# Rework of the image-0 prologue: how statistics and the first projection steps of image 1 are interleaved with the projection of image 0

A Trainium2 kernel in Tile, reviewed for correctness before it was run.

## The reference

~~~python
import numpy as np
import jax
import jax.numpy as jnp
def _softmax(x, axis=-1):
    return jax.nn.softmax(x, axis=axis)
def _gelu(x):
    return jax.nn.gelu(x, approximate=True)
def _silu(x):
    return jax.nn.silu(x)
def _sigmoid(x):
    return jax.nn.sigmoid(x)
def _layernorm(x, axis=-1, eps=1e-5):
    m = jnp.mean(x, axis=axis, keepdims=True)
    v = jnp.var(x, axis=axis, keepdims=True)
    return (x - m) / jnp.sqrt(v + eps)
def _scatter_add(tgt, idx, src, axis=0):
    return tgt.at[idx].add(src)
def _segment_sum(src, seg, n):
    return jax.ops.segment_sum(src, seg, n)
kernel_name = 'mk_conv_preact_d2_conv_nchw512_53fb84'
def setup_inputs(seed: int = 0):
    np.random.seed(seed)
    _w = jnp.asarray
    def _rec_inputs():
        import jax
        import jax.numpy as jnp
        _gk = jax.random.key(seed)
        x = -0.0003929 + 0.9999 * jax.random.normal(jax.random.fold_in(_gk, 1), (8, 512, 64, 64), jnp.float32)
        return x
    x = _rec_inputs()
    def _L0_conv_setup():
        import jax, jax.numpy as jnp
        import numpy as np
        HEADS = 8
        OFFSET_GROUPS = 8
        DIM_HEAD = 64
        DOWNSAMPLE = 4
        OFFSET_SCALE = 4.0
        def grid_sample_bilinear(img, grid):
            N, C, H, W = img.shape
            gx = ((grid[..., 0] + 1.0) * W - 1.0) * 0.5
            gy = ((grid[..., 1] + 1.0) * H - 1.0) * 0.5
            x0 = jnp.floor(gx)
            y0 = jnp.floor(gy)
            x1 = x0 + 1.0
            y1 = y0 + 1.0
            wx1 = gx - x0
            wx0 = 1.0 - wx1
            wy1 = gy - y0
            wy0 = 1.0 - wy1
            img_flat = img.reshape(N, C, H * W)
            def gather(yi, xi):
                valid = (yi >= 0) & (yi <= H - 1) & (xi >= 0) & (xi <= W - 1)
                yc = jnp.clip(yi, 0, H - 1).astype(jnp.int32)
                xc = jnp.clip(xi, 0, W - 1).astype(jnp.int32)
                idx = (yc * W + xc).reshape(N, 1, -1)
                vals = jnp.take_along_axis(img_flat, idx, axis=2)
                return vals * valid.reshape(N, 1, -1).astype(img.dtype)
            out = gather(y0, x0) * (wy0 * wx0).reshape(N, 1, -1) + gather(y0, x1) * (wy0 * wx1).reshape(N, 1, -1) + gather(y1, x0) * (wy1 * wx0).reshape(N, 1, -1) + gather(y1, x1) * (wy1 * wx1).reshape(N, 1, -1)
            return out.reshape(N, C, grid.shape[1], grid.shape[2])
        key = jax.random.key(seed)
        ks = jax.random.split(key, 6)
        b, dim, h, w = (8, 512, 64, 64)
        inner = DIM_HEAD * HEADS
        odim = inner // OFFSET_GROUPS
        return {'x': jax.random.normal(ks[0], (b, dim, h, w), jnp.float32), 'w_q': jax.random.normal(ks[1], (inner, dim), jnp.float32) * 0.02, 'w_off1': jax.random.normal(ks[2], (odim,), jnp.float32) * 0.02, 'b_off1': jnp.zeros((odim,), jnp.float32), 'w_off2': jax.random.normal(ks[3], (2, odim), jnp.float32) * 0.02, 'w_kv': jax.random.normal(ks[4], (2 * inner, inner), jnp.float32) * 0.02, 'w_out': jax.random.normal(ks[5], (dim, inner), jnp.float32) * 0.02, 'b_out': jnp.zeros((dim,), jnp.float32)}
    _L0_conv_all = _L0_conv_setup()
    _L0_conv_in = {k: v for k, v in _L0_conv_all.items() if k in ('w_q', 'w_off1', 'b_off1', 'w_off2', 'w_kv', 'w_out', 'b_out', )}
    del _L0_conv_all
    def _L1_conv_setup():
        import jax, jax.numpy as jnp
        import numpy as np
        from jax import lax
        C = 32
        IN_SIZE = 32
        OUT_SIZE = 256
        def conv1x1(x, w, b):
            return jnp.einsum('bchw,oc->bohw', x, w) + b[None, :, None, None]
        def depthwise_conv(x, w, b):
            k = jnp.transpose(w, (2, 3, 1, 0))
            y = lax.conv_general_dilated(x, k, window_strides=(2, 2), padding=((1, 1), (1, 1)), dimension_numbers=('NCHW', 'HWIO', 'NCHW'), feature_group_count=C)
            return y + b[None, :, None, None]
        def depthwise_deconv(x, w, b):
            wf = w[:, :, ::-1, ::-1]
            k = jnp.transpose(wf, (2, 3, 1, 0))
            y = lax.conv_general_dilated(x, k, window_strides=(1, 1), padding=((1, 2), (1, 2)), lhs_dilation=(2, 2), dimension_numbers=('NCHW', 'HWIO', 'NCHW'), feature_group_count=C)
            return y + b[None, :, None, None]
        key = jax.random.key(seed)
        ks = jax.random.split(key, 14)
        s = 0.05
        return {'x': jax.random.normal(ks[0], (16, 512, 64, 64), jnp.float32), 'conv_w': jax.random.normal(ks[1], (C, 512), jnp.float32) * s, 'conv_b': jax.random.normal(ks[2], (C,), jnp.float32) * s, 'dw_w': jax.random.normal(ks[3], (C, 1, 3, 3), jnp.float32) * s, 'dw_b': jax.random.normal(ks[4], (C,), jnp.float32) * s, 'fc1_w': jax.random.normal(ks[5], (OUT_SIZE, IN_SIZE * IN_SIZE), jnp.float32) * s, 'fc1_b': jax.random.normal(ks[6], (OUT_SIZE,), jnp.float32) * s, 'fc2_w': jax.random.normal(ks[7], (IN_SIZE * IN_SIZE, OUT_SIZE), jnp.float32) * s, 'fc2_b': jax.random.normal(ks[8], (IN_SIZE * IN_SIZE,), jnp.float32) * s, 'de_w': jax.random.normal(ks[9], (C, 1, 3, 3), jnp.float32) * s, 'de_b': jax.random.normal(ks[10], (C,), jnp.float32) * s, 'out_w': jax.random.normal(ks[11], (512, C), jnp.float32) * s, 'out_b': jax.random.normal(ks[12], (512,), jnp.float32) * s}
    _L1_conv_all = _L1_conv_setup()
    _L1_conv_in = {k: v for k, v in _L1_conv_all.items() if k in ('conv_w', 'conv_b', 'dw_w', 'dw_b', 'fc1_w', 'fc1_b', 'fc2_w', 'fc2_b', 'de_w', 'de_b', 'out_w', 'out_b', )}
    del _L1_conv_all
    return {
        "x": x,
        "L0_conv_w_q": _L0_conv_in["w_q"],
        "L0_conv_w_off1": _L0_conv_in["w_off1"],
        "L0_conv_b_off1": _L0_conv_in["b_off1"],
        "L0_conv_w_off2": _L0_conv_in["w_off2"],
        "L0_conv_w_kv": _L0_conv_in["w_kv"],
        "L0_conv_w_out": _L0_conv_in["w_out"],
        "L0_conv_b_out": _L0_conv_in["b_out"],
        "L1_conv_conv_w": _L1_conv_in["conv_w"],
        "L1_conv_conv_b": _L1_conv_in["conv_b"],
        "L1_conv_dw_w": _L1_conv_in["dw_w"],
        "L1_conv_dw_b": _L1_conv_in["dw_b"],
        "L1_conv_fc1_w": _L1_conv_in["fc1_w"],
        "L1_conv_fc1_b": _L1_conv_in["fc1_b"],
        "L1_conv_fc2_w": _L1_conv_in["fc2_w"],
        "L1_conv_fc2_b": _L1_conv_in["fc2_b"],
        "L1_conv_de_w": _L1_conv_in["de_w"],
        "L1_conv_de_b": _L1_conv_in["de_b"],
        "L1_conv_out_w": _L1_conv_in["out_w"],
        "L1_conv_out_b": _L1_conv_in["out_b"],
    }
def reference(x, L0_conv_w_q, L0_conv_w_off1, L0_conv_b_off1, L0_conv_w_off2, L0_conv_w_kv, L0_conv_w_out, L0_conv_b_out, L1_conv_conv_w, L1_conv_conv_b, L1_conv_dw_w, L1_conv_dw_b, L1_conv_fc1_w, L1_conv_fc1_b, L1_conv_fc2_w, L1_conv_fc2_b, L1_conv_de_w, L1_conv_de_b, L1_conv_out_w, L1_conv_out_b):
    import jax
    import jax.numpy as jnp
    def _L0_conv_ref(x, w_q, w_off1, b_off1, w_off2, w_kv, w_out, b_out):
        import jax, jax.numpy as jnp
        import numpy as np
        HEADS = 8
        OFFSET_GROUPS = 8
        DIM_HEAD = 64
        DOWNSAMPLE = 4
        OFFSET_SCALE = 4.0
        def grid_sample_bilinear(img, grid):
            N, C, H, W = img.shape
            gx = ((grid[..., 0] + 1.0) * W - 1.0) * 0.5
            gy = ((grid[..., 1] + 1.0) * H - 1.0) * 0.5
            x0 = jnp.floor(gx)
            y0 = jnp.floor(gy)
            x1 = x0 + 1.0
            y1 = y0 + 1.0
            wx1 = gx - x0
            wx0 = 1.0 - wx1
            wy1 = gy - y0
            wy0 = 1.0 - wy1
            img_flat = img.reshape(N, C, H * W)
            def gather(yi, xi):
                valid = (yi >= 0) & (yi <= H - 1) & (xi >= 0) & (xi <= W - 1)
                yc = jnp.clip(yi, 0, H - 1).astype(jnp.int32)
                xc = jnp.clip(xi, 0, W - 1).astype(jnp.int32)
                idx = (yc * W + xc).reshape(N, 1, -1)
                vals = jnp.take_along_axis(img_flat, idx, axis=2)
                return vals * valid.reshape(N, 1, -1).astype(img.dtype)
            out = gather(y0, x0) * (wy0 * wx0).reshape(N, 1, -1) + gather(y0, x1) * (wy0 * wx1).reshape(N, 1, -1) + gather(y1, x0) * (wy1 * wx0).reshape(N, 1, -1) + gather(y1, x1) * (wy1 * wx1).reshape(N, 1, -1)
            return out.reshape(N, C, grid.shape[1], grid.shape[2])
        b, dim, h, w = x.shape
        g = OFFSET_GROUPS
        inner = DIM_HEAD * HEADS
        scale = DIM_HEAD ** (-0.5)
        q = jnp.einsum('oc,bchw->bohw', w_q, x)
        oi = q.reshape(b * g, inner // g, h, w)
        t = oi[:, :, ::DOWNSAMPLE, ::DOWNSAMPLE] * w_off1[None, :, None, None] + b_off1[None, :, None, None]
        t = jax.nn.gelu(t, approximate=False)
        off = jnp.einsum('oc,bchw->bohw', w_off2, t)
        off = jnp.tanh(off) * OFFSET_SCALE
        gh, gw = off.shape[-2:]
        gy, gx = jnp.meshgrid(jnp.arange(gh, dtype=x.dtype), jnp.arange(gw, dtype=x.dtype), indexing='ij')
        vg_h = gy[None] + off[:, 0]
        vg_w = gx[None] + off[:, 1]
        vg_h = 2.0 * vg_h / max(gh - 1, 1) - 1.0
        vg_w = 2.0 * vg_w / max(gw - 1, 1) - 1.0
        vgrid = jnp.stack((vg_h, vg_w), axis=-1)
        kv_feats = grid_sample_bilinear(oi, vgrid)
        kv_feats = kv_feats.reshape(b, inner, gh, gw)
        kv = jnp.einsum('oc,bchw->bohw', w_kv, kv_feats)
        k, v = jnp.split(kv, 2, axis=1)
        def to_tokens(t):
            bb, c, hh, ww = t.shape
            return t.reshape(bb, HEADS, DIM_HEAD, hh * ww).transpose(0, 1, 3, 2)
        qh = to_tokens(q * scale)
        kh = to_tokens(k)
        vh = to_tokens(v)
        sim = jnp.einsum('bhid,bhjd->bhij', qh, kh)
        attn = jax.nn.softmax(sim, axis=-1)
        out = jnp.einsum('bhij,bhjd->bhid', attn, vh)
        out = out.transpose(0, 1, 3, 2).reshape(b, inner, h, w)
        return jnp.einsum('oc,bchw->bohw', w_out, out) + b_out[None, :, None, None]
    def _L1_conv_ref(x, conv_w, conv_b, dw_w, dw_b, fc1_w, fc1_b, fc2_w, fc2_b, de_w, de_b, out_w, out_b):
        import jax, jax.numpy as jnp
        import numpy as np
        from jax import lax
        C = 32
        IN_SIZE = 32
        OUT_SIZE = 256
        def conv1x1(x, w, b):
            return jnp.einsum('bchw,oc->bohw', x, w) + b[None, :, None, None]
        def depthwise_conv(x, w, b):
            k = jnp.transpose(w, (2, 3, 1, 0))
            y = lax.conv_general_dilated(x, k, window_strides=(2, 2), padding=((1, 1), (1, 1)), dimension_numbers=('NCHW', 'HWIO', 'NCHW'), feature_group_count=C)
            return y + b[None, :, None, None]
        def depthwise_deconv(x, w, b):
            wf = w[:, :, ::-1, ::-1]
            k = jnp.transpose(wf, (2, 3, 1, 0))
            y = lax.conv_general_dilated(x, k, window_strides=(1, 1), padding=((1, 2), (1, 2)), lhs_dilation=(2, 2), dimension_numbers=('NCHW', 'HWIO', 'NCHW'), feature_group_count=C)
            return y + b[None, :, None, None]
        y = conv1x1(x, conv_w, conv_b)
        y = depthwise_conv(y, dw_w, dw_b)
        B = y.shape[0]
        y = y.reshape(B, C, IN_SIZE * IN_SIZE)
        y = jnp.einsum('bcn,on->bco', y, fc1_w) + fc1_b
        y = jnp.einsum('bco,no->bcn', y, fc2_w) + fc2_b
        y = y.reshape(B, C, IN_SIZE, IN_SIZE)
        y = depthwise_deconv(y, de_w, de_b)
        y = conv1x1(y, out_w, out_b)
        return y
    def _gn(v, G=32, eps=1e-5):
        B_, C_, H_, W_ = v.shape
        g = v.reshape(B_, G, C_ // G, H_, W_)
        m = jnp.mean(g, axis=(2, 3, 4), keepdims=True)
        s = jnp.var(g, axis=(2, 3, 4), keepdims=True)
        return ((g - m) / jnp.sqrt(s + eps)).reshape(v.shape)
    def _ln_c(v, eps=1e-6):
        m = jnp.mean(v, axis=1, keepdims=True)
        s = jnp.var(v, axis=1, keepdims=True)
        return (v - m) / jnp.sqrt(s + eps)
    def _ln_t(v, eps=1e-5):
        m = jnp.mean(v, axis=-1, keepdims=True)
        s = jnp.var(v, axis=-1, keepdims=True)
        return (v - m) / jnp.sqrt(s + eps)
    def _to_tokens(v):
        B_, C_, H_, W_ = v.shape
        return v.reshape(B_, C_, H_ * W_).transpose(0, 2, 1)
    def _from_tokens(t, like):
        B_, C_, H_, W_ = like.shape
        return t.transpose(0, 2, 1).reshape(B_, C_, H_, W_)
    x = x + _L0_conv_ref(_gn(x), L0_conv_w_q, L0_conv_w_off1, L0_conv_b_off1, L0_conv_w_off2, L0_conv_w_kv, L0_conv_w_out, L0_conv_b_out)
    x = x + _L1_conv_ref(_gn(x), L1_conv_conv_w, L1_conv_conv_b, L1_conv_dw_w, L1_conv_dw_b, L1_conv_fc1_w, L1_conv_fc1_b, L1_conv_fc2_w, L1_conv_fc2_b, L1_conv_de_w, L1_conv_de_b, L1_conv_out_w, L1_conv_out_b)
    return x
~~~

## The kernel before

This version deadlocked:

~~~text
DeadlockException: Deadlock detected!
Tile gs0_1_563 (needed by I-564, InstTensorCopy from kernel.py::135) is waiting for a slot of tag 'gs0' of pool 'small' (bufs=1); all of that tag's slots are held by gs0_0_188.
If the tiles on a line above must be live at the same time, raise bufs= for their tag or give some of them another tag.
  line 919, in kernel: with tile.TileContext(nc) as tc:
~~~

~~~python
from contextlib import ExitStack
from itertools import chain, islice
import concourse.bass as bass
import concourse.tile as tile
from concourse import mybir
from concourse._compat import with_exitstack
from concourse.masks import make_identity
F32 = mybir.dt.float32
I32 = mybir.dt.int32
AF = mybir.ActivationFunctionType
ALU = mybir.AluOpType
AX = mybir.AxisListType
PSUM = bass.MemoryType.PSUM
DRAM = bass.MemoryType.DRAM
P = 128
B = 8
C = 512
NCC = C // P
HW = 64
N = HW * HW
TP = 512
NT = N // TP
NQ = TP // P
HEADS = 8
DH = 64
NK = 256
SCALE = 0.125
OFF_SCALE = 4.0
CB = 32
ROWS = 16
NB = NK + 32
EPS = 1e-5
V_WOFF1, V_BOFF1, V_BOUT, V_CONVB = 0, 1, 2, 6
V_DWW, V_DWB, V_DEW, V_DEB, V_OUTB, V_FC1B, V_OFF2 = 7, 16, 17, 26, 27, 31, 33
V_N = 37
K_GRP, K_BASE, K_GRPNO = 0, 128, 160
K_N = 176
LOGIT_MAX = 60.0
@with_exitstack
def kernel_body(
    ctx: ExitStack,
    tc: tile.TileContext,
    x: bass.AP,
    w_qT: bass.AP,
    w_kvT: bass.AP,
    w_outT: bass.AP,
    conv_wT: bass.AP,
    fc1_wT: bass.AP,
    fc2_wT: bass.AP,
    fc2_bias: bass.AP,
    out_wT: bass.AP,
    vecs: bass.AP,
    consts: bass.AP,
    out: bass.AP,
):
    nc = tc.nc
    xs = x.rearrange("b (cc p) n -> b p cc n", p=P)
    outs = out.rearrange("b (cc p) n -> b p cc n", p=P)
    cpool = ctx.enter_context(tc.tile_pool(name="cpool", bufs=1))
    esp = ctx.enter_context(tc.tile_pool(name="esp", bufs=4))
    t2 = ctx.enter_context(tc.tile_pool(name="t2", bufs=2))
    gp = ctx.enter_context(tc.tile_pool(name="gp", bufs=2))
    small = ctx.enter_context(tc.tile_pool(name="small", bufs=1))
    ps_s = ctx.enter_context(tc.tile_pool(name="ps_s", bufs=2, space=PSUM))
    ps_a = ctx.enter_context(tc.tile_pool(name="ps_a", bufs=1, space=PSUM))
    ps_mm = ctx.enter_context(tc.tile_pool(name="ps_mm", bufs=2, space=PSUM))
    dpool = ctx.enter_context(tc.tile_pool(name="dpool", bufs=2, space=DRAM))
    regions = [cpool.tile([P, NCC, N], F32, name=f"image{j}") for j in range(2)]
    spares = [cpool.tile([P, NCC, TP], F32, name=f"spare{j}") for j in range(2)]
    wbuf = cpool.tile([P, NCC, TP], F32, name="wbuf")
    wflat = wbuf.rearrange("p a n -> p (a n)")
    wout = cpool.tile([P, NCC, C], F32, name="wout")
    kt = cpool.tile([P, NCC, NK], F32, name="kt")
    vt = cpool.tile([P, 2, C], F32, name="vt")
    convw = cpool.tile([P, NCC, CB], F32, name="convw")
    outw = cpool.tile([P, C], F32, name="outw")
    fc2b = cpool.tile([P, NB], F32, name="fc2b")
    place = {b: b for b in range(B)}
    region = {b: b % 2 for b in range(B)}
    def spot(b, k):
        j = region[b]
        k %= NT + 1
        return spares[j] if k == NT else regions[j][:, :, k * TP : (k + 1) * TP]
    def x_tile(b, t):
        return spot(b, t + 1)
    def q_tile(b, t):
        return spot(b, t)
    def out_tile(b, t):
        return spot(b, t - 1)
    ident = cpool.tile([P, P], F32, name="ident")
    make_identity(nc, ident)
    cst = cpool.tile([P, K_N], F32, name="cst")
    nc.sync.dma_start(cst, consts)
    vec = cpool.tile([P, V_N], F32, name="vec")
    nc.sync.dma_start(vec, vecs)
    nhalf = cpool.tile([P, NCC], F32, name="nhalf")
    nc.vector.memset(nhalf, -0.5)
    sel = cpool.tile([P, NCC, DH], F32, name="sel")
    nc.vector.memset(sel, 0.0)
    for hp in range(NCC):
        nc.vector.memset(sel[:, hp, hp::NCC], 1.0)
    fold = cpool.tile([P, CB], F32, name="fold")
    nc.vector.tensor_add(fold, ident[:, 0:CB], ident[:, CB : 2 * CB])
    for j in range(2, 4):
        nc.vector.tensor_add(fold, fold, ident[:, j * CB : (j + 1) * CB])
    bounds = cpool.tile([P, B, NCC], F32, name="bounds")
    def load_wq():
        nc.sync.dma_start(wbuf, w_qT.rearrange("(cc p) o -> p cc o", p=P))
    def load_wkv(part):
        wv = w_kvT.rearrange("(cc p) o -> p cc o", p=P)
        nc.sync.dma_start(wbuf, wv[:, :, part * C : (part + 1) * C])
    def load_weights_late():
        nc.sync.dma_start(wout, w_outT.rearrange("(cc p) o -> p cc o", p=P))
        nc.sync.dma_start(convw, conv_wT.rearrange("(cc p) o -> p cc o", p=P))
        nc.sync.dma_start(outw, out_wT)
        nc.sync.dma_start(fc2b, fc2_bias)
    def col(k, n=1):
        return vec[:, k : k + n]
    def drain(*gens):
        for gen in gens:
            for _ in gen:
                pass
    def new_stats(which, b):
        return small.tile([P, NCC, NT, 6], F32, tag=f"st{which}", name=f"st{which}_{b}")
    def group_stats(st, which, b):
        nm = f"{which}_{b}"
        mv = small.tile([P, NCC, 2], F32, tag="mv", name=f"mv{nm}")
        for cc in range(NCC):
            nc.vector.bn_aggr(mv[:, cc, :], st[:, cc].rearrange("p t s -> p (t s)"))
        mean, var = mv[:, :, 0], mv[:, :, 1]
        yield None
        gps = ps_mm.tile([P, TP], F32, tag="mm", name=f"gps{nm}")
        nc.tensor.matmul(gps[:, :NCC], cst[:, K_GRP : K_GRP + P], mean, start=True, stop=True)
        gs = small.tile([P, 2, NCC], F32, tag=f"gs{which}", name=f"gs{nm}")
        nc.vector.tensor_copy(gs[:, 0], gps[:, :NCC])
        dv = small.tile([P, NCC], F32, tag="dv", name=f"dv{nm}")
        nc.vector.tensor_sub(dv, mean, gs[:, 0])
        nc.vector.tensor_mul(dv, dv, dv)
        nc.vector.tensor_add(dv, dv, var)
        yield None
        gps2 = ps_mm.tile([P, TP], F32, tag="mm", name=f"gpsb{nm}")
        nc.tensor.matmul(gps2[:, :NCC], cst[:, K_GRP : K_GRP + P], dv, start=True, stop=True)
        ve = small.tile([P, NCC], F32, tag="ve", name=f"ve{nm}")
        nc.vector.tensor_scalar_add(ve, gps2[:, :NCC], EPS)
        nc.gpsimd.tensor_tensor(gs[:, 1], ve, nhalf, ALU.pow)
        yield None
        return gs
    both_pools = ((t2, "t2"), (gp, "g"))
    def load_x(b, order=range(NT)):
        for t in order:
            nc.sync.dma_start(x_tile(b, t), xs[place[b]][:, :, t * TP : (t + 1) * TP])
    def norm_x(b, st, order=range(NT)):
        for t in order:
            for cc in range(NCC):
                nc.vector.bn_stats(st[:, cc, t, :], x_tile(b, t)[:, cc, :])
                yield None
    def project_q(b, st, mq, qd, pools):
        gs = yield from group_stats(st, 0, b)
        qd_px = qd.rearrange("(g h p j) d -> h p g (j d)", g=HEADS, p=P, j=2)
        def normalise(t):
            xt = x_tile(b, t)
            for cc in range(NCC):
                (nc.vector if b == t == 0 else nc.gpsimd).tensor_scalar(
                    xt[:, cc, :],
                    xt[:, cc, :],
                    gs[:, 0, cc : cc + 1],
                    gs[:, 1, cc : cc + 1],
                    ALU.subtract,
                    ALU.mult,
                )
        def by_pixel(t, k, bank=(ps_a, "pa")):
            h, ch = divmod(k, 2)
            px = q_tile(b, t)[:, :, 2 * P * h : 2 * P * (h + 1)].rearrange(
                "p c (n j) -> p c j n", j=2
            )
            pt = bank[0].tile([P, 2, 2 * P], F32, tag=bank[1], name=f"pqt_{b}_{t}_{k}")
            for j in range(2):
                for i in range(2):
                    nc.tensor.transpose(
                        pt[:, j, i * P : (i + 1) * P], px[:, 2 * ch + i, j, :], ident
                    )
            pool, tag = pools[k % len(pools)]
            qr = pool.tile([P, C], F32, tag=tag, name=f"qr_{b}_{t}_{k}")
            qr_out = qr.rearrange("p (g j d) -> p j g d", j=2, d=DH)
            qr_in = pt.rearrange("p j (g d) -> p j g d", d=DH)
            if k % 2:
                nc.vector.tensor_copy(qr_out, qr_in)
            else:
                nc.scalar.copy(qr_out, qr_in)
            nc.sync.dma_start(
                qd_px[2 * t + h, :, 4 * ch : 4 * ch + 4, :],
                qr.rearrange("p (g m) -> p g m", g=4),
            )
        normalise(0)
        yield None
        for t in range(NT):
            xt, qt = x_tile(b, t), q_tile(b, t)
            if t + 1 < NT:
                normalise(t + 1)
            for oc in range(NCC):
                pq = ps_mm.tile([P, TP], F32, tag="mm", name=f"pq_{b}_{t}_{oc}")
                for cc in range(NCC):
                    nc.tensor.matmul(
                        pq,
                        wbuf[:, cc, oc * P : (oc + 1) * P],
                        xt[:, cc, :],
                        start=(cc == 0),
                        stop=(cc == NCC - 1),
                    )
                nc.scalar.copy(qt[:, oc, :], pq)
                yield 4
                if t:
                    by_pixel(t - 1, oc)
                    yield 0.64
            if mq is not None:
                nc.vector.tensor_reduce(
                    mq[:, t, :], qt, axis=AX.X, op=ALU.max, apply_absolute_value=True
                )
        for q in range(NQ):
            by_pixel(NT - 1, q, ((ps_a, "pa"), (ps_mm, "mm"))[q % 2])
            yield 0.64
            if q % 2:
                yield None
    def sample(b, qd):
        while phase[0] == 0:
            yield None
        flat = spares[region[b]].rearrange("p a n -> p (a n)")
        qs = flat[:, : NCC * NK].rearrange("p (c k) -> p c k", c=NCC)
        feats = flat[:, NCC * NK :].rearrange("p (c k) -> p c k", c=NCC)
        for cc in range(NCC):
            grid = regions[region[b]][:, cc, :].rearrange("p (i r j k) -> p i r j k", i=16, r=4, k=4)
            nc.scalar.activation(
                qs[:, cc, :].rearrange("p (i j) -> p i j", i=16),
                grid[:, :, 0, :, 0],
                AF.Gelu,
                bias=col(V_BOFF1),
                scale=col(V_WOFF1),
            )
        yield None
        po = ps_mm.tile([P, TP], F32, tag="mm", name=f"po_{b}")
        for h in range(2):
            for hp in range(NCC):
                k = h * 16 + hp * 4
                nc.tensor.matmul(
                    po[:, k : k + 4],
                    qs[:, hp, h * P : (h + 1) * P],
                    col(V_OFF2, 4),
                    start=True,
                    stop=True,
                )
        pos = small.tile([P, 32], F32, tag="pos", name=f"pos_{b}")
        nc.scalar.activation(pos, po[:, :32], AF.Tanh)
        yield None
        nc.vector.scalar_tensor_tensor(
            pos, pos, OFF_SCALE, cst[:, K_BASE : K_BASE + 32], ALU.mult, ALU.add
        )
        nc.vector.tensor_scalar(pos, pos, 2.0 / 15.0, -1.0, ALU.mult, ALU.add)
        nc.vector.tensor_scalar(pos, pos, 1.0, float(HW), ALU.add, ALU.mult)
        nc.vector.tensor_scalar(pos, pos, -1.0, 0.5, ALU.add, ALU.mult)
        ci = small.tile([P, 32], I32, tag="ci", name=f"ci_{b}")
        nc.vector.tensor_copy(ci, pos)
        lo = small.tile([P, 32], F32, tag="lo", name=f"lo_{b}")
        wgt = small.tile([P, 2, 32], F32, tag="wgt", name=f"wgt_{b}")
        nc.vector.tensor_copy(lo, ci)
        nc.vector.tensor_tensor(wgt[:, 0, :], lo, pos, ALU.is_gt)
        nc.vector.tensor_sub(lo, lo, wgt[:, 0, :])
        nc.vector.tensor_scalar(lo, lo, 0.0, float(HW - 2), ALU.max, ALU.min)
        nc.vector.tensor_sub(wgt[:, 0, :], pos, lo)
        nc.vector.tensor_scalar_add(wgt[:, 1, :], wgt[:, 0, :], -1.0)
        nc.vector.scalar_tensor_tensor(wgt, wgt, -1.0, wgt, ALU.mult, ALU.max)
        nc.vector.tensor_scalar(wgt, wgt, -1.0, 1.0, ALU.mult, ALU.add)
        nc.vector.tensor_scalar_max(wgt, wgt, 0.0)
        lov = lo.rearrange("p (hg a) -> p hg a", a=2)
        wgtv = wgt.rearrange("p k (hg a) -> p k hg a", a=2)
        rowf = small.tile([P, 2, 16], F32, tag="rowf", name=f"rowf_{b}")
        wt = small.tile([P, 2, 16, 2], F32, tag="wt", name=f"wt_{b}")
        nc.vector.scalar_tensor_tensor(
            rowf[:, 0, :], cst[:, K_GRPNO : K_GRPNO + 16], float(N), lov[:, :, 0], ALU.mult, ALU.add
        )
        nc.vector.scalar_tensor_tensor(
            rowf[:, 0, :], lov[:, :, 1], float(HW), rowf[:, 0, :], ALU.mult, ALU.add
        )
        nc.vector.tensor_scalar_add(rowf[:, 1, :], rowf[:, 0, :], float(HW))
        for ky in range(2):
            for kx in range(2):
                nc.vector.tensor_mul(wt[:, ky, :, kx], wgtv[:, ky, :, 1], wgtv[:, kx, :, 0])
        row = small.tile([P, 2, 16], I32, tag="row", name=f"row_{b}")
        nc.vector.tensor_copy(row, rowf)
        held = []
        acc = [flat[:, h * C : (h + 1) * C].rearrange("p (g d) -> p g d", d=DH) for h in range(2)]
        def weigh(h, half, ky, g):
            i = h * HEADS + 4 * half
            w = wt[:, ky, i : i + 4, :].unsqueeze(3).to_broadcast([P, 4, 2, DH])
            a = acc[h][:, 4 * half : 4 * half + 4, :]
            nc.vector.tensor_mul(g, g, w)
            if ky == 0:
                nc.vector.tensor_add(a, g[:, :, 0, :], g[:, :, 1, :])
            else:
                nc.vector.tensor_add(a, a, g[:, :, 0, :])
                nc.vector.tensor_add(a, a, g[:, :, 1, :])
        def to_channels(h):
            pt = ps_mm.tile([P, TP], F32, tag="mm", name=f"pf_{b}_{h}")
            for cc in range(NCC):
                nc.tensor.transpose(
                    pt[:, cc * P : (cc + 1) * P],
                    acc[h][:, 2 * cc : 2 * cc + 2, :].rearrange("p g d -> p (g d)"),
                    ident,
                )
            nc.scalar.copy(
                feats[:, :, h * P : (h + 1) * P], pt.rearrange("p (c k) -> p c k", c=NCC)
            )
        steps = [(h, half, ky) for h in range(2) for half in range(2) for ky in range(2)]
        for n in range(len(steps) + 3):
            if n >= 3 and n % 4 == 2:
                to_channels((n - 3) // 4)
            if 2 <= n < len(steps) + 2:
                weigh(*steps[n - 2], held.pop(0))
            if n < len(steps):
                h, half, ky = steps[n]
                g = gp.tile([P, 4, 2, DH], F32, tag="g", name=f"g_{b}_{n}")
                for i in range(4):
                    k = h * HEADS + 4 * half + i
                    nc.gpsimd.indirect_dma_start(
                        g[:, i, :, :].rearrange("p j d -> p (j d)"),
                        None,
                        qd[:, :],
                        bass.IndirectOffsetOnAxis(ap=row[:, ky, k : k + 1], axis=0),
                    )
                held.append(g)
            yield None
            if n % 2:
                yield None
    def feats_of(b):
        flat = spares[region[b]].rearrange("p a n -> p (a n)")
        return flat[:, NCC * NK :].rearrange("p (c k) -> p c k", c=NCC)
    def project_k(b, mq, w=None):
        feats = feats_of(b)
        for oc in range(NCC):
            pk = ps_mm.tile([P, TP], F32, tag="mm", name=f"pk_{b}_{oc}")
            for cc in range(NCC):
                nc.tensor.matmul(
                    pk[:, :NK],
                    (w[cc // 2][:, cc % 2] if w else wbuf[:, cc])[:, oc * P : (oc + 1) * P],
                    feats[:, cc, :],
                    start=(cc == 0),
                    stop=(cc == NCC - 1),
                )
            nc.scalar.mul(kt[:, oc, :], pk[:, :NK], SCALE)
        if w is None:
            load_wkv(1)
        if mq is not None:
            mk = small.tile([P, 2, NCC], F32, tag="mk", name=f"mk_{b}")
            nc.vector.tensor_reduce(
                mk[:, 0, :], kt, axis=AX.X, op=ALU.max, apply_absolute_value=True
            )
            nc.vector.tensor_reduce(
                mk[:, 1, :], mq.rearrange("p t c -> p c t"), axis=AX.X, op=ALU.max
            )
            nc.vector.tensor_mul(bounds[:, b, :], mk[:, 0, :], mk[:, 1, :])
    def project_v(b, w=None):
        feats = feats_of(b)
        for h in range(2):
            pv = ps_mm.tile([P, TP], F32, tag="mm", name=f"pv_{b}_{h}")
            for cc in range(NCC):
                nc.tensor.matmul(
                    pv,
                    feats[:, cc, h * P : (h + 1) * P],
                    w[cc // 2][:, cc % 2] if w else wbuf[:, cc, :],
                    start=(cc == 0),
                    stop=(cc == NCC - 1),
                )
            nc.scalar.copy(vt[:, h, :], pv)
    exps, sums = {}, {}
    def logits(b, t, hp):
        qt = q_tile(b, t)
        es = exps[b, t, hp] = []
        for kc in range(2):
            ps = ps_s.tile([P, 2, TP], F32, tag="s", name=f"ps_{b}_{t}_{hp}_{kc}")
            for a in range(2):
                r = DH * a
                nc.tensor.matmul(
                    ps[:, a, :],
                    kt[r : r + DH, hp, kc * P : (kc + 1) * P],
                    qt[r : r + DH, hp, :],
                    start=True,
                    stop=True,
                )
            e = esp.tile([P, 2, TP], F32, tag="es", name=f"es_{b}_{t}_{hp}_{kc}")
            nc.scalar.activation(e, ps, AF.Exp)
            es.append(e)
    def weighted_values(b, t, hp):
        es = exps.pop((b, t, hp))
        pa = ps_a.tile([P, TP], F32, tag="pa", name=f"pa_{b}_{t}_{hp}")
        for kc in range(2):
            for a in range(2):
                hd = 2 * hp + a
                nc.tensor.matmul(
                    pa[a * DH : (a + 1) * DH, :],
                    vt[:, kc, hd * DH : (hd + 1) * DH],
                    es[kc][:, a, :],
                    start=(kc == 0),
                    stop=(kc == 1),
                )
        nc.scalar.copy(q_tile(b, t)[:, hp, :], pa)
        sums[b, t, hp] = es
    def add_exps(b, t, hp):
        es = sums[b, t, hp]
        nc.vector.tensor_add(es[0], es[0], es[1])
    denominators, unscaled = {}, []
    def sum_exps(b, t, hp):
        e = sums.pop((b, t, hp))[0]
        if hp == 0:
            denominators[b, t] = ps_a.tile([P, TP], F32, tag="pn", name=f"pn_{b}_{t}")
        pn = denominators[b, t]
        for a in range(2):
            nc.tensor.matmul(
                pn[a * DH : (a + 1) * DH, :],
                sel[:, hp, :],
                e[:, a, :],
                start=(hp == 0),
                stop=(hp == NCC - 1),
            )
        if hp == NCC - 1:
            rn = small.tile([P, TP], F32, tag="rn", name=f"rn_{b}_{t}")
            nc.vector.reciprocal(rn, denominators.pop((b, t)))
            unscaled.extend((b, t, k, rn) for k in range(NCC))
    def scale_two():
        for _ in range(min(2, len(unscaled))):
            b, t, hp, rn = unscaled.pop(0)
            rb = small.tile([P, TP], F32, tag="rb", name=f"rb_{b}_{t}_{hp}")
            nc.vector.stream_shuffle(rb, rn, [hp] * 32)
            ao = q_tile(b, t)[:, hp, :]
            nc.vector.tensor_mul(ao, ao, rb)
    def load_residual(b, t, oc):
        nc.sync.dma_start(
            out_tile(b, t)[:, oc, :], xs[place[b]][:, oc, t * TP : (t + 1) * TP]
        )
    def project_out(b, t, oc, st):
        ao, xt = q_tile(b, t), out_tile(b, t)
        pp = ps_mm.tile([P, TP], F32, tag="mm", name=f"pp_{b}_{t}_{oc}")
        for hp in range(NCC):
            nc.tensor.matmul(
                pp,
                wout[:, hp, oc * P : (oc + 1) * P],
                ao[:, hp, :],
                start=(hp == 0),
                stop=(hp == NCC - 1),
            )
        nc.vector.scalar_tensor_tensor(
            xt[:, oc, :], pp, col(V_BOUT + oc), xt[:, oc, :], ALU.add, ALU.add
        )
        nc.vector.bn_stats(st[:, oc, t, :], xt[:, oc, :])
    def store(b, t):
        nc.sync.dma_start(outs[place[b]][:, :, t * TP : (t + 1) * TP], out_tile(b, t))
    def attention_max(b, t):
        qt = q_tile(b, t)
        for hp in range(NCC):
            pa = ps_a.tile([P, TP], F32, tag="pa", name=f"pa_{b}_{t}_{hp}")
            for a in range(2):
                hd, r = 2 * hp + a, DH * a
                nm = f"{b}_{t}_{hd}"
                ps = ps_s.tile([P, NQ, NK], F32, tag="s", name=f"ps_{nm}")
                for q in range(NQ):
                    nc.tensor.matmul(
                        ps[:, q, :],
                        qt[r : r + DH, hp, q * P : (q + 1) * P],
                        kt[r : r + DH, hp, :],
                        start=True,
                        stop=True,
                    )
                sm = small.tile([P, 2, NQ], F32, tag="sm", name=f"sm_{nm}")
                nc.vector.tensor_reduce(sm[:, 0, :], ps, axis=AX.X, op=ALU.max, negate=True)
                es = esp.tile([P, NQ, NK], F32, tag="es", name=f"es_{nm}")
                for q in range(NQ):
                    nc.scalar.activation(
                        es[:, q, :],
                        ps[:, q, :],
                        AF.Exp,
                        bias=sm[:, 0, q : q + 1],
                        accum_out=sm[:, 1, q : q + 1],
                    )
                nc.vector.reciprocal(sm[:, 1, :], sm[:, 1, :])
                nc.vector.tensor_mul(es, es, sm[:, 1, :].unsqueeze(2).to_broadcast([P, NQ, NK]))
                for kc in range(2):
                    pt = ps_mm.tile([P, TP], F32, tag="mm", name=f"pe_{nm}_{kc}")
                    for q in range(NQ):
                        nc.tensor.transpose(
                            pt[:, q * P : (q + 1) * P], es[:, q, kc * P : (kc + 1) * P], ident
                        )
                    et = t2.tile([P, TP], F32, tag="t2", name=f"et_{nm}_{kc}")
                    nc.vector.tensor_copy(et, pt)
                    nc.tensor.matmul(
                        pa[r : r + DH, :],
                        vt[:, kc, hd * DH : (hd + 1) * DH],
                        et,
                        start=(kc == 0),
                        stop=(kc == 1),
                    )
            nc.scalar.copy(qt[:, hp, :], pa)
    def layer1(b, st, add, banks, place, v):
        w2 = {}
        for half in range(2):
            for oc, (pool, tag) in enumerate(both_pools):
                w2[half, oc] = pool.tile([P, 2 * NK], F32, tag=tag, name=f"w2_{b}_{half}_{oc}")
                nc.sync.dma_start(
                    w2[half, oc],
                    fc2_wT[oc * P : (oc + 1) * P, half * 2 * NK : (half + 1) * 2 * NK],
                )
        gs = yield from group_stats(st, 1, b)
        cw = small.tile([P, NCC, CB], F32, tag="cw", name=f"cw_{b}")
        nc.vector.tensor_mul(cw, convw, gs[:, 1].unsqueeze(2).to_broadcast([P, NCC, CB]))
        yield None
        py = [ps_mm.tile([P, TP], F32, tag="mm", name=f"py_{b}_{h}") for h in range(2)]
        for h in range(2):
            for cc in range(NCC):
                for rb in range(4):
                    nc.tensor.matmul(
                        py[h][rb * CB : (rb + 1) * CB, :],
                        cw[:, cc, :],
                        out_tile(b, 2 * rb + h)[:, cc, :],
                        start=(cc == 0),
                        stop=(cc == NCC - 1),
                    )
        y = wflat[:, : (ROWS + 1) * (HW + 1)].rearrange("p (r c) -> p r c", c=HW + 1)
        nc.vector.memset(y[:, :, 0:1], 0.0)
        nc.vector.memset(y[0:CB, 0:1, :], 0.0)
        for h in range(2):
            nc.scalar.copy(
                y[:, 1 + 8 * h : 9 + 8 * h, 1:], py[h].rearrange("p (r c) -> p r c", c=HW)
            )
        pb = ps_mm.tile([P, TP], F32, tag="mm", name=f"pb_{b}")
        for cc in range(NCC):
            for rb in range(4):
                nc.tensor.matmul(
                    pb[rb * CB : (rb + 1) * CB, 0:1],
                    cw[:, cc, :],
                    gs[:, 0, cc : cc + 1],
                    start=(cc == 0),
                    stop=(cc == NCC - 1),
                )
        yb = small.tile([P, 1], F32, tag="yb", name=f"yb_{b}")
        nc.vector.tensor_sub(yb, col(V_CONVB), pb[:, 0:1])
        nc.vector.tensor_scalar_add(y[:, 1:, 1:], y[:, 1:, 1:], yb)
        for rb in range(1, 4):
            nc.vector.tensor_copy(
                y[rb * CB : (rb + 1) * CB, 0, 1:], y[(rb - 1) * CB : rb * CB, ROWS, 1:]
            )
        w1 = [place[:, rb, :].rearrange("p (h o) -> p h o", h=2) for rb in range(4)]
        f1 = fc1_wT.rearrange("(k p) o -> p k o", p=P)
        for rb in range(4):
            nc.sync.dma_start(w1[rb], f1[:, 2 * rb : 2 * rb + 2, :])
        yield None
        o = (ROWS + 1) * (HW + 1)
        z = wflat[:, o : o + NK]
        z3 = z.rearrange("p (i j) -> p i j", j=32)
        for k in range(9):
            ki, kj = divmod(k, 3)
            yk = y[:, ki : ki + 15 : 2, kj : kj + 63 : 2]
            w = col(V_DWW + k)
            if k == 0:
                nc.vector.tensor_scalar(z3, yk, w, col(V_DWB), ALU.mult, ALU.add)
            else:
                nc.vector.scalar_tensor_tensor(z3, yk, w, z3, ALU.mult, ALU.add)
        yield None
        pz = ps_mm.tile([P, TP], F32, tag="mm", name=f"pz_{b}")
        for h in range(2):
            nc.tensor.transpose(pz[:, h * P : (h + 1) * P], z[:, h * P : (h + 1) * P], ident)
        o += NK
        zT = wflat[:, o : o + 2 * P].rearrange("p (h c) -> p h c", h=2)
        nc.vector.tensor_copy(zT, pz[:, : 2 * P].rearrange("p (h c) -> p h c", h=2))
        yield None
        ph = ps_mm.tile([P, TP], F32, tag="mm", name=f"ph_{b}")
        for k in range(8):
            rb, h = divmod(k, 2)
            j = k % 4
            nc.tensor.matmul(
                ph[j * CB : (j + 1) * CB, : 2 * P],
                zT[:, h, rb * CB : (rb + 1) * CB],
                w1[rb][:, h, :],
                start=(k < 4),
                stop=(k >= 4),
            )
        parts4 = z
        nc.scalar.copy(parts4, ph[:, : 2 * P])
        yield None
        pt = ps_mm.tile([P, TP], F32, tag="mm", name=f"pht_{b}")
        for oc in range(2):
            nc.tensor.matmul(
                pt[:, oc * CB : (oc + 1) * CB],
                parts4[:, oc * P : (oc + 1) * P],
                fold,
                start=True,
                stop=True,
            )
        hT = small.tile([P, 2, CB], F32, tag="hT", name=f"hT_{b}")
        for oc in range(2):
            nc.vector.tensor_scalar_add(
                hT[:, oc, :], pt[:, oc * CB : (oc + 1) * CB], col(V_FC1B + oc)
            )
        yield None
        pu = ps_mm.tile([P, TP], F32, tag="mm", name=f"pu_{b}")
        for n0, n, rbs in ((0, NK, 4), (NK, 32, 3)):
            for oc in range(2):
                for rb in range(rbs):
                    half, c0 = divmod(rb * NK + n0, 2 * NK)
                    nc.tensor.matmul(
                        pu[rb * CB : (rb + 1) * CB, n0 : n0 + n],
                        hT[:, oc, :],
                        w2[half, oc][:, c0 : c0 + n],
                        start=(oc == 0),
                        stop=(oc == 1),
                    )
        o += 2 * P
        u = wflat[:, o : o + 9 * 33].rearrange("p (i j) -> p i j", j=33)
        nc.vector.memset(u[:, :, 32:33], 0.0)
        nc.vector.memset(u[3 * CB :, 8:9, :], 0.0)
        for r, n in ((slice(0, 3 * CB), 9), (slice(3 * CB, P), 8)):
            nc.vector.tensor_tensor(
                u[r, :n, 0:32],
                pu[r, : n * 32].rearrange("p (i j) -> p i j", j=32),
                fc2b[r, : n * 32].rearrange("p (i j) -> p i j", j=32),
                ALU.add,
            )
        for h in range(2):
            for a in range(2):
                for c in range(2):
                    vk = v[:, h, :].rearrange("p (r c) -> p r c", c=HW)[:, a::2, c::2]
                    taps = [
                        (3 * wr + wc, dr, dc)
                        for wr, dr in (((2, 0), (0, 1)) if a else ((1, 0),))
                        for wc, dc in (((2, 0), (0, 1)) if c else ((1, 0),))
                    ]
                    for n, (k, dr, dc) in enumerate(taps):
                        uk = u[:, 4 * h + dr : 4 * h + dr + 4, dc : dc + 32]
                        w = col(V_DEW + k)
                        if n == 0:
                            nc.vector.tensor_scalar(vk, uk, w, col(V_DEB), ALU.mult, ALU.add)
                        else:
                            nc.vector.scalar_tensor_tensor(vk, uk, w, vk, ALU.mult, ALU.add)
            yield None
        products = [(h, oc, rb) for h in range(2) for oc in range(NCC) for rb in range(4)]
        while products:
            done = []
            for po in banks(f"po1_{b}_{len(products)}"):
                if not products:
                    break
                h, oc, rb = products.pop(0)
                nc.tensor.matmul(
                    po,
                    outw[rb * CB : (rb + 1) * CB, oc * P : (oc + 1) * P],
                    v[rb * CB : (rb + 1) * CB, h, :],
                    start=True,
                    stop=True,
                )
                done.append((2 * rb + h, oc, po))
            for t, oc, po in done:
                add(b, t, oc, po)
            yield None
    def few_banks(name):
        for i in range(2 + phase[0]):
            pool, tag = ((ps_mm, "mm"), (ps_a, "pa"))[i == 0]
            yield pool.tile([P, TP], F32, tag=tag, name=f"{name}_{i}")
    def all_banks(name):
        for i in range(2):
            ps = ps_s.tile([P, 2, TP], F32, tag="s", name=f"{name}_{i}")
            for a in range(2):
                yield ps[:, a, :]
    def layer1_last(b, st, other):
        odd = iter((k, cc) for k in range(1, NT) for cc in range(NCC))
        def add(b, t, oc, po):
            xt = out_tile(b, t)[:, oc, :]
            o = outs[place[b]][:, oc, t * TP : (t + 1) * TP]
            if oc % 2:
                k, cc = next(odd)
                part = spot(other, k)[:, cc, :]
                nc.scalar.activation(part, po, AF.Identity, bias=col(V_OUTB + oc))
                nc.gpsimd.dma_start(o, part, accum_op=ALU.add)
            else:
                nc.vector.scalar_tensor_tensor(xt, po, col(V_OUTB + oc), xt, ALU.add, ALU.add)
                nc.sync.dma_start(o, xt)
        return layer1(b, st, add, all_banks, spot(other, 0), wbuf[:, 0:2, :])
    def store_odd(b, t):
        for oc in range(1, NCC, 2):
            nc.sync.dma_start(
                outs[place[b]][:, oc, t * TP : (t + 1) * TP], out_tile(b, t)[:, oc, :]
            )
    parts = {}
    def add_in_dram(b, t, oc, po):
        k = parts[b] = parts.get(b, -1) + 1
        if k % 3 < 2:
            pool, tag = both_pools[k % 3]
            part = pool.tile([P, TP], F32, tag=tag, name=f"part_{b}_{t}_{oc}")
        else:
            part = spot(b, 0)[:, 2 + k // 3 % 2, :]
        nc.scalar.activation(part, po, AF.Identity, bias=col(V_OUTB + oc))
        nc.gpsimd.dma_start(
            outs[place[b]][:, oc, t * TP : (t + 1) * TP], part, accum_op=ALU.add
        )
    ROUNDS = NT * NCC
    phase = [1]
    LAG = NCC + 1
    names = [(b, t, hp) for b in range(B) for t in range(NT) for hp in range(NCC)]
    st1s, mqs = {}, {}
    def next_image(b):
        n = b + 1
        if b:
            free = spot(b - 1, 0)
            first = layer1(
                b - 1, st1s.pop(b - 1), add_in_dram, few_banks, free, free[:, 0:2, :]
            )
            other = iter(())
            if n < B:
                st = new_stats(0, n)
                blocks = norm_x(n, st)
                other = ready_q(n, st)
            first_load, first_block = 6, 10
            started = False
            loads = {first_load + 3 * t // 2: t for t in range(NT)}
            slot = 0
            while first:
                if next(first, "end") == "end":
                    first = None
                if n < B:
                    if slot in loads:
                        load_x(n, (loads[slot],))
                    if slot == max(loads) + 1:
                        load_wq()
                    if slot >= first_block and phase[0]:
                        for _ in range(5):
                            if blocks and next(blocks, "end") == "end":
                                blocks = None
                    if blocks is None and (first is None or not started):
                        next(other)
                        started = True
                slot += 1
                yield None
            yield from other
        if n < B:
            yield from sample(n, qds[n])
    qds = {}
    def ready_q(n, st):
        qds[n] = dpool.tile([N * HEADS, DH], F32, tag="qd", name=f"qd_{n}")
        mqs[n] = small.tile([P, NT, NCC], F32, tag=f"mq{n % 2}", name=f"mq_{n}")
        yield from project_q(n, st, mqs[n], qds[n], both_pools if n > 1 else both_pools[:1])
        if n:
            load_wkv(0)
    with tc.manual_schedule():
        load_x(0)
        load_wq()
        load_x(1)
        wkv = [
            [esp.tile([P, 2, C], F32, tag="es", name=f"wkv_{i}_{j}") for j in range(2)]
            for i in range(2)
        ]
        for i in range(2):
            for j in range(2):
                w = w_kvT.rearrange("(cc p) o -> p cc o", p=P)
                nc.sync.dma_start(wkv[i][j], w[:, 2 * j : 2 * j + 2, i * C : (i + 1) * C])
        load_weights_late()
        st = new_stats(0, 0)
        drain(norm_x(0, st))
        st = (st, new_stats(0, 1))
        other = ready_q(1, st[1])
        ahead = chain(norm_x(1, st[1]), islice(other, 4))
        for n, step in enumerate(ready_q(0, st[0])):
            if n >= 3 * NCC:
                next(ahead, None)
        drain(ahead)
        for step in sample(0, qds[0]):
            room = 7
            while room > 0:
                room -= next(other, 7) or 7
        project_k(0, mqs.pop(0), wkv[0])
        project_v(0, wkv[1])
        drain(other)
        logits(*names[0])
        for g in range(len(names) + LAG):
            b, r = divmod(g, ROUNDS)
            if r == 0 and b < B:
                beside = next_image(b)
                st1s[b] = new_stats(1, b)
            def fill(room):
                while room > 0:
                    done = next(beside, None)
                    if done is None:
                        break
                    room -= done
            if 0 <= g - 1 < len(names):
                sum_exps(*names[g - 1])
            scale_two()
            if g < len(names):
                weighted_values(*names[g])
            if g + 1 < len(names):
                logits(*names[g + 1])
            if g < len(names):
                add_exps(*names[g])
            phase[0] = 0
            if r >= LAG:
                fill(37)
            if g - LAG >= 0:
                ob, ot, oc = names[g - LAG]
                project_out(ob, ot, oc, st1s[ob])
                if oc == NCC - 1:
                    (store if ob < B - 1 else store_odd)(ob, ot)
            k = g + 1 - LAG
            if 0 <= k < len(names) and k % NCC < 2:
                for oc in (2 * (k % NCC), 2 * (k % NCC) + 1):
                    load_residual(*names[k - k % NCC + oc])
            phase[0] = 1
            if r >= LAG - 1:
                fill(37)
            if b + 1 < B:
                if r == ROUNDS - 2:
                    drain(beside)
                    project_k(b + 1, mqs.pop(b + 1))
                if r == ROUNDS - 1:
                    project_v(b + 1)
        drain(layer1_last(B - 1, st1s.pop(B - 1), B - 2))
    halves = wflat[:, :P]
    nc.vector.memset(halves, 0.0)
    for r in (0, DH):
        nc.vector.memset(halves[r : r + DH, r : r + DH], 1.0)
    pf = ps_mm.tile([P, TP], F32, tag="mm", name="pf_bound")
    nc.tensor.matmul(
        pf[:, : B * NCC], halves, bounds.rearrange("p b c -> p (b c)"), start=True, stop=True
    )
    fl = small.tile([P, 2], F32, tag="fl", name="fl")
    nc.vector.tensor_reduce(fl[:, 0:1], pf[:, : B * NCC], axis=AX.X, op=ALU.max)
    nc.vector.tensor_scalar(fl[:, 1:2], fl[:, 0:1], LOGIT_MAX, None, ALU.is_gt)
    pc = ps_mm.tile([P, TP], F32, tag="mm", name="pf_count")
    ones = wflat[:, P : 2 * P]
    nc.vector.memset(ones, 1.0)
    nc.tensor.matmul(pc[:, 0:1], ones, fl[:, 1:2], start=True, stop=True)
    count = small.tile([P, 1], I32, tag="count", name="count")
    nc.vector.tensor_copy(count, pc[:, 0:1])
    large = nc.values_load(count[0:1, 0:1], min_val=0, max_val=P)
    with tc.If(large > 0):
        with tc.For_i(0, B, 1) as i:
            b = "m"
            place[b], region[b] = i, 0
            qd = dpool.tile([N * HEADS, DH], F32, tag="qd", name=f"qd_{b}")
            load_wq()
            load_x(b)
            st0, st1 = new_stats(0, b), new_stats(1, b)
            drain(norm_x(b, st0), project_q(b, st0, None, qd, both_pools), sample(b, qd))
            load_wkv(0)
            project_k(b, None)
            project_v(b)
            for t in range(NT):
                attention_max(b, t)
                for oc in range(NCC):
                    load_residual(b, t, oc)
                    project_out(b, t, oc, st1)
                store_odd(b, t)
            drain(layer1_last(b, st1, 1))
def kernel(**inputs):
    import numpy as np
    import concourse.bacc as _bacc
    from concourse.bass_utils import run_bass_kernel_spmd as _run
    i = {k: np.asarray(v) for k, v in inputs.items()}
    f4 = np.float32
    def quad(a):
        return np.tile(a, (P // a.shape[0], 1))
    def cols(a):
        return a.reshape(-1, P).T
    off2 = np.zeros((P, 4), f4)
    off2[:DH, 0:2] = i["L0_conv_w_off2"].T
    off2[DH:, 2:4] = i["L0_conv_w_off2"].T
    vecs = np.concatenate(
        [
            quad(i["L0_conv_w_off1"][:, None]),
            quad(i["L0_conv_b_off1"][:, None]),
            cols(i["L0_conv_b_out"]),
            quad(i["L1_conv_conv_b"][:, None]),
            quad(i["L1_conv_dw_w"].reshape(CB, 9)),
            quad(i["L1_conv_dw_b"][:, None]),
            quad(i["L1_conv_de_w"].reshape(CB, 9)),
            quad(i["L1_conv_de_b"][:, None]),
            cols(i["L1_conv_out_b"]),
            cols(i["L1_conv_fc1_b"]),
            off2,
        ],
        axis=1,
    )
    fc2_wT = np.zeros((2 * P, 4 * NK + 32), f4)
    fc2_wT[:, : 4 * NK] = i["L1_conv_fc2_w"].T
    fc2_b = np.zeros(4 * NK + 32, f4)
    fc2_b[: 4 * NK] = i["L1_conv_fc2_b"]
    fc2_bias = np.repeat(np.stack([fc2_b[r * NK : r * NK + NB] for r in range(4)]), CB, axis=0)
    consts = np.zeros((P, K_N), f4)
    consts[:, K_GRP : K_GRP + P] = np.kron(np.eye(P // 16), np.full((16, 16), 1 / 16))
    p = np.arange(P)
    base = np.zeros((P, 2, HEADS, 2), f4)
    for h in range(2):
        base[:, h, :, 0] = (h * 8 + p // 16)[:, None]
    base[:, :, :, 1] = (p % 16)[:, None, None]
    consts[:, K_BASE : K_BASE + 32] = base.reshape(P, 32)
    consts[:, K_GRPNO : K_GRPNO + 16] = np.tile(np.arange(HEADS), 2)
    arrays = {
        "x": i["x"].reshape(B, C, N),
        "w_qT": i["L0_conv_w_q"].T,
        "w_kvT": i["L0_conv_w_kv"].T,
        "w_outT": i["L0_conv_w_out"].T,
        "conv_wT": i["L1_conv_conv_w"].T,
        "fc1_wT": i["L1_conv_fc1_w"].T,
        "fc2_wT": fc2_wT,
        "fc2_bias": fc2_bias,
        "out_wT": quad(i["L1_conv_out_w"].T),
        "vecs": vecs,
        "consts": consts,
    }
    arrays = {f"in_{k}_dram": np.ascontiguousarray(v) for k, v in arrays.items()}
    nc = _bacc.Bacc("TRN2", target_bir_lowering=False, num_devices=1)
    args = [
        nc.dram_tensor(k, v.shape, mybir.dt.from_np(v.dtype), kind="ExternalInput").ap()
        for k, v in arrays.items()
    ]
    args.append(nc.dram_tensor("out_dram", (B, C, N), F32, kind="ExternalOutput").ap())
    with tile.TileContext(nc) as tc:
        kernel_body(tc, *args)
    r = _run(nc, [arrays], core_ids=[0])
    return r.results[0]["out_dram"].reshape(B, C, HW, HW)
~~~

## The change

While image 0 is normalised and projected to q, the prologue also takes image 1's batch-norm statistics and gets its q projection under way, so that PE and GpSimd have work during the sampling of image 0. The new loop starts image 1's statistics blocks at step 12, one block per step. It then takes exactly four steps of image 1's `ready_q` during the last projection tile of image 0. By that point image 0 has issued all its normalisation, so the single-buffered group statistics can change hands.

~~~diff
--- before.py
+++ after.py
@@ -1,6 +1,5 @@
 from contextlib import ExitStack
-from itertools import chain, islice
 import concourse.bass as bass
 import concourse.tile as tile
 from concourse import mybir
 from concourse._compat import with_exitstack
@@ -758,15 +757,14 @@
                 nc.sync.dma_start(wkv[i][j], w[:, 2 * j : 2 * j + 2, i * C : (i + 1) * C])
         load_weights_late()
         st = new_stats(0, 0)
         drain(norm_x(0, st))
-        st = (st, new_stats(0, 1))
-        other = ready_q(1, st[1])
-        ahead = chain(norm_x(1, st[1]), islice(other, 4))
-        for n, step in enumerate(ready_q(0, st[0])):
-            if n >= 3 * NCC:
-                next(ahead, None)
-        drain(ahead)
+        for n, step in enumerate(ready_q(0, st)):
+            if n == 3 * NCC:
+                st = new_stats(0, 1)
+                blocks, other = norm_x(1, st), ready_q(1, st)
+            if n >= 3 * NCC and next(blocks, "end") == "end" and 15 * NCC <= n < 16 * NCC:
+                next(other)
         for step in sample(0, qds[0]):
             room = 7
             while room > 0:
                 room -= next(other, 7) or 7
~~~

## The check

The check is the build for the chip, then a run in the instruction-level simulator with its race detector on. The run must end, and the outputs must be finite and agree with the reference within bounds. The ways it can end:

A. it passes
B. a data race: two accesses to the same memory (SBUF, PSUM or DRAM) that nothing orders, a PSUM bank conflict among them
C. a semaphore race: a wait that different increments can meet, or an increment or clear that is not ordered with a wait and can change what the wait sees
D. deadlock or hang: instructions wait on each other for ever, whether the build finds the cycle, the simulator stops, or the run times out
E. NaN or inf turns up in an output or on the way
F. wrong values: finite, but they differ from the reference by more than the check allows
G. a read of memory that was never written or still holds another tile's data, or an access out of bounds
H. the build refuses the kernel: no space, an operand or instruction that the hardware rules do not allow, or a check of the builder such as low-precision accumulation
I. the chip stops the program with an error

## The review, before the run

The schedule is manual, so a slot deadlock can arise when a tile's first write precedes, in program order, the last access of the tile holding its slot. The four `next(other)` calls deserve the least trust, so they come first.

**Step numbering of `ready_q(0, st)`.**
- `group_stats` yields at n=0..2, and `normalise(0)` at n=3.
- t=0 yields four times (n=4..7). Each of t=1..7 yields eight times, so t=6 is n=48..55 and t=7 is n=56..63.
- The tail adds six yields (n=64..69).

**`gs0` (bufs=1).** Its only readers are the `normalise` calls. `if t + 1 < NT: normalise(t + 1)` issues `normalise(7)` at the start of t=6, before the yield n=48. In the new loop `other` advances only at `15 * NCC <= n < 16 * NCC`, that is n=60..63.
- n=60 runs `bn_aggr`.
- n=61 runs `nc.vector.tensor_copy(gs[:, 0], ...)`, the first write of `gs0_1`.
- That is 13 steps after the last reader of `gs0_0` was issued. In the old order this write came at n=45, ahead of `normalise(6)` and `normalise(7)`, which explains the reported deadlock.

**`st0` (bufs=1).** `st0_0` is last read by `bn_aggr` before n=0. `st0_1` is first written at n=12. Rebinding `st` is harmless because each generator received its argument when it was created.

**Statistics complete before use.** `norm_x` has 32 yields, consumed at n=12..43. The generator returns "end" from n=44 on, and n=60 is well past that. A yielded `None` never equals "end".

**`mv`, `dv`, `ve`.** Image 0 finishes with them by n=2; image 1 uses them at n=60..62. `mq0` and `mq1` are separate tags. `qd_0` and `qd_1` are separate tiles.

**PSUM.** `gps`, `gps2`, `pq`, `pt` and `po` are each written and evacuated between two yields, so `mm` (2) and `pa` (1) never carry a tile across the interleave. Banks: 4 for `s`, 2 for `pa`/`pn`, 2 for `mm`, total 8.

**Rolling storage.** Image 1 lives in `regions[1]` and `spares[1]`, disjoint from image 0. Its early `normalise(0)` touches only its own `x_tile(1, 0)`. `wbuf` holds w_q until `load_wkv(0)` at the end of `ready_q(1)`. Image 0 takes K and V weights from `wkv` in `esp`.

**Control flow.** `other` is bound at n=12, which always occurs, and has about 70 yields, so the bare `next(other)` cannot stop early. After four steps it sits just past `normalise(0)`; the `sample(0, ...)` loop and `drain(other)` consume the rest. No use of `chain` or `islice` remains.

**Later slots, which the old failure could have hidden.**
- `es` (4): `sum_exps(g-1)` precedes `logits(g+1)`, leaving two tiles each for g and g+1.
- `g` (2): `weigh(*steps[n - 2], ...)` runs before `g_n` is allocated.
- `rn`: four uses, two per round, finish before the next denominator.
- `st1`: `group_stats(1, b-1)` reads it in the fill of r=4; the next image first writes it at r=5.
- `w2` holds both `t2` and both `g` slots until `pu`. Meanwhile the next image takes no step of its `ready_q`, because its statistics blocks start only at slot 10, after `pu`.

**Later data reuse.** `load_wq` at slot 17 follows the last read of `u` at slot 10. `project_k(b+1)` at r=30 follows the last `logits` of image b. `project_v(b+1)` at r=31 follows its last `weighted_values`.

**Space.** Pools total about 206 to 207 KiB per partition against the roughly 208 usable that the Trainium skill's SBUF page gives. This is tight, but the change adds no tag.

**Numerics and races.** Arithmetic is unchanged; only issue order moves. Tile derives dependencies from that order, and no manual semaphore is involved.

The remaining risk lies in parts the build never reached before.

Chances: A 86%, B 2%, C 0.5%, D 5%, E 0.5%, F 3%, G 1.5%, H 1%, I 0.5%.

Forecast: A

## The result

The version passed the check.

## Why

**The slot that failed before: `gs0` in `small`, bufs=1.**
- In the earlier version, code order was as follows. Image 0's `group_stats` writes the holder, `gs0_0`. The `normalise` calls of image 0 then read it.
- The waiter, `gs0_1`, gets its first write, `nc.vector.tensor_copy(gs[:, 0], gps[:, :NCC])`, while those reads are still being issued.
- Counting yields of `ready_q(0, ...)`: three in `group_stats` (n=0..2), one after `normalise(0)` (n=3), four for t=0 (n=4..7), then eight per t. That puts t=5 at n=40..47, t=6 at n=48..55 and t=7 at n=56..63.
- The old `ahead` took 32 statistics steps at n=12..43, then the first step of `other` at n=44. The copy into `gs0_1` therefore came at n=45.
- `normalise(7)` is issued by `if t + 1 < NT: normalise(t + 1)` at the start of t=6, just before n=48. One reader of the holder thus came after the waiter's first write in code order and, on GpSimd, stood behind image 1's `ALU.pow` call (n=46), which depends on that write, and the slot could not come free. This matches the message that names `gs0_1_563` as the waiter and `gs0_0_188` as the holder.

**What now orders it.** The test `15 * NCC <= n < 16 * NCC` lets `other` move, within this loop, only at n=60..63. The `bn_aggr` calls run at n=60 and the copy into `gs0_1` at n=61, 13 steps after `normalise(7)` was issued. Every reader of `gs0_0` now precedes the write that needs its slot. Dropping the lower bound would restore the first step at n=44 and the copy at n=45, the order that the earlier build shows to deadlock. With a first step at n=46 the copy would fall at n=47; n=47 would be the first start that puts the copy after `normalise(7)` (not run).

**Statistics before use.** `next(blocks, "end")` stands to the left of the window test, so it runs at every n >= 12. The 32 blocks finish at n=43, and the call returns "end" from n=44. Image 1's `bn_aggr` at n=60 therefore reads a full `st`, and its in-place `normalise(0)` at n=63 follows every `bn_stats` on that data.

With the window test put first, only four blocks would be issued, at n=60..63, and `other` would not be stepped in this loop. The sampling loop would then reach `bn_aggr` with most of `st` unwritten (not run).

**Other single buffers.** `st0_0` has its last read before n=0 and `st0_1` its first write at n=12. Image 0 is done with `mv`, `dv` and `ve` by n=2. The PSUM tiles of this stretch are written and read out between two yields, so interleaving the two generators holds no extra bank.

**Sequence length.** Four `next(other)` calls are what `islice(other, 4)` took. They end after image 1's `normalise(0)`; the sampling loop and then `drain(other)` take the rest.

**Not settled.** The pass does not show how near the outputs are to the bound, whether the `tc.If(large > 0)` branch was taken, or whether the later start costs time. The message names waiter and holder but not the outstanding reader; `normalise(7)` comes from counting.

## On a chip

Nothing shown was run on a chip, so the simulator pass leaves hardware timing and accuracy open there. The Trainium skill's page "ScalarE: Activation LUTs" reports a measured `exp` error of up to 165 ULP, and nothing shown says whether the simulator reproduces such table errors for the `AF.Exp`, `AF.Gelu` and `AF.Tanh` calls.

## The review in hindsight

The forecast was right. The deciding step was the yield table set against the window n=60..63, which put the first write of `gs0_1` at n=61 and the last reader of `gs0_0` before n=48. Following the other single-buffered tags past the old failure point was also sound, since the first deadlock could have hidden a second.

There are two slips. The review calls the `normalise` calls the only readers of `gs0`, but `nc.vector.tensor_sub(dv, mean, gs[:, 0])` reads it too; for image 0 that is at n=1, so nothing changes. The review also says that the old write at n=45 came "ahead of `normalise(6)` and `normalise(7)`". `normalise(6)` is issued at the start of t=5, before n=40, so only `normalise(7)` was still to come. The review's own table, with t=6 at n=48..55, places t=5 at n=40..47 and shows this. The conclusion is unaffected, but the old schedule missed by one call: its copy stood at n=45, ahead of `normalise(7)`.

## What to carry to other kernels

When two generators are interleaved under a manual schedule, number the yields of each. For every bufs=1 tag, place the new tile's first write against the old tile's last reader. A prefetching call such as `normalise(t + 1)` moves that last reader earlier than the loop trip that uses its data, so count where it is issued. Where a step has a side effect inside an `and` chain, check which tests to its left can cut it off, and that each is meant to.
